# A change to a kernel

A Trainium2 kernel in Tile. Each change is traced through the code before it is run; then its result is given, and at the end why.

## The inputs

From the reference program:

~~~python
kernel_name = 'mk_conv_seq_d2_conv_nchw256_6d8f5b'
~~~

The reference program's inputs, by name, type and shape:

~~~text
x: float32 [4, 256, 64, 64]
L0_conv_wq: float32 [32, 256]
L0_conv_bq: float32 [32]
L0_conv_wk: float32 [32, 256]
L0_conv_bk: float32 [32]
L0_conv_wv: float32 [256, 256]
L0_conv_bv: float32 [256]
L0_conv_gamma: float32 [1]
L1_conv_gn1_w: float32 [256]
L1_conv_gn1_b: float32 [256]
L1_conv_f_w: float32 [96, 256]
L1_conv_f_b: float32 [96]
L1_conv_v_w: float32 [96, 256]
L1_conv_v_b: float32 [96]
L1_conv_proj_w: float32 [256, 96]
L1_conv_proj_b: float32 [256]
L1_conv_sim_alpha: float32 []
L1_conv_sim_beta: float32 []
L1_conv_ls1: float32 [256]
L1_conv_gn2_w: float32 [256]
L1_conv_gn2_b: float32 [256]
L1_conv_mlp_w1: float32 [1024, 256]
L1_conv_mlp_b1: float32 [1024]
L1_conv_mlp_w2: float32 [256, 1024]
L1_conv_mlp_b2: float32 [256]
L1_conv_ls2: float32 [256]
L1_conv_dw_w: float32 [256]
L1_conv_dw_g: float32 [256]
L1_conv_dw_b: float32 [256]
L1_conv_dw_m: float32 [256]
L1_conv_dw_v: float32 [256]
L1_conv_pw_w: float32 [256, 256]
L1_conv_pw_g: float32 [256]
L1_conv_pw_b: float32 [256]
L1_conv_pw_m: float32 [256]
L1_conv_pw_v: float32 [256]
~~~

## The kernel

This version passes the check below. Parts that the changes do not touch are left out, as marked.

~~~python
from contextlib import ExitStack
import concourse.bass as bass
import concourse.tile as tile
from concourse import mybir
from concourse.masks import make_identity
from concourse._compat import with_exitstack
F32 = mybir.dt.float32
F32R = mybir.dt.float32r
AF = mybir.ActivationFunctionType
ALU = mybir.AluOpType
AX = mybir.AxisListType
P = 128
B, C, H, W = 4, 256, 64, 64
N = H * W
KC = C // P
NB = 512
NBLK = N // NB
XT = 1024
D = 32
HEADS, HD = 4, 24
ED = HEADS * HD
HID = 4 * C
GN_EPS = 1e-5
# ... lines 24 to 30 stand in the diff
PAIR = slice(B11, B12 + 1), slice(B21, B22 + 1, 3)
PC = [
    "gn1_w", "gn1_b", "gn2_w", "gn2_b", "ls1", "proj_b", "ls2", "mlp_b2",
    "dw_w", "dw_g", "dw_b", "dw_m", "dw_v", "pw_g", "pw_b", "pw_m", "pw_v",
]
PV = {"b1": 0, "f_b": 8, "bq": 9, "bk": 10, "alpha": 11, "beta": 12, "gamma": 13}
NPV = 14
K_H4, K_H64, K_BD, K_POOL = 0, 4, 68, 164
NK = 676
@with_exitstack
def attention_then_cluster_block(
    ctx: ExitStack,
    tc: tile.TileContext,
    x: bass.AP,
    wqk: bass.AP,
    wv: bass.AP,
    wfv: bass.AP,
    wproj: bass.AP,
    w1: bass.AP,
    w2: bass.AP,
    wpw: bass.AP,
    pc: bass.AP,
    pv: bass.AP,
    bv: bass.AP,
    v_b: bass.AP,
    consts: bass.AP,
    out: bass.AP,
):
    nc = tc.nc
    PSUM = bass.MemoryType.PSUM
    const = ctx.enter_context(tc.tile_pool(name="const", bufs=1))
    big = ctx.enter_context(tc.tile_pool(name="big", bufs=1))
    spool = ctx.enter_context(tc.tile_pool(name="spool", bufs=3 + SLOTS))
    swap = ctx.enter_context(tc.tile_pool(name="swap", bufs=1))
    work = ctx.enter_context(tc.tile_pool(name="work", bufs=2))
    small = ctx.enter_context(tc.tile_pool(name="small", bufs=2))
    ps_s = ctx.enter_context(tc.tile_pool(name="ps_s", bufs=2, space=PSUM))
    ps_a = ctx.enter_context(tc.tile_pool(name="ps_a", bufs=1, space=PSUM))
    ps_m = ctx.enter_context(tc.tile_pool(name="ps_m", bufs=2, space=PSUM))
    dram = ctx.enter_context(tc.tile_pool(name="dram", bufs=2, space=bass.MemoryType.DRAM))
    def everywhere(dst, rows, name):
        d = dram.tile([NB], F32, tag="row", name=f"row_{name}")
        nc.sync.dma_start(out=d.rearrange("(a b) -> a b", b=D), in_=rows)
        nc.sync.dma_start(out=dst, in_=d.partition_broadcast(P))
    def load_x(b, t, dma=nc.sync):
        xb = x[b].rearrange("(k p) h w -> p k (h w)", p=P)
        xt = spool.tile([P, KC, XT], F32, tag="s", name=f"x_{b}_{t}")
        for k in range(KC):
            dma.dma_start(out=xt[:, k, :], in_=xb[:, k, t * XT : (t + 1) * XT])
        return xt
# ... lines 81 to 95 left out
    for r in range(RG):
# ... lines 97 to 113 left out
    def load_mix(b):
        own_w["mix"] = swap.tile([P, KC, 2, 2 * ED + 32], F32, tag="mix", name=f"mix_{b}")
        for f in range(2):
            nc.sync.dma_start(
                out=own_w["mix"][:, :, f, 16 : 16 + 2 * ED],
                in_=wfv.rearrange("(k p) m -> p k m", p=P),
            )
# ... lines 121 to 123 left out
    def load_rest():
        load_mix("first")
# ... lines 126 to 141 left out
    nc.vector.tensor_tensor(left, ident, avg, ALU.subtract)
# ... lines 143 to 164 left out
    def load_mlp(b):
        w1_s = own_w["w1"] = swap.tile([P, KC, HID], F32, tag="w1", name=f"w1_{b}")
        w2_s = own_w["w2"] = swap.tile([P, HID // P, C], F32, tag="w2", name=f"w2_{b}")
        nc.sync.dma_start(out=w1_s, in_=w1.rearrange("(k p) m -> p k m", p=P))
        nc.sync.dma_start(out=w2_s, in_=w2.rearrange("(k p) m -> p k m", p=P))
        own_w["q"] = [
            w1_s[:, k, h * HID // 2 : (h + 1) * HID // 2] for k in range(KC) for h in range(2)
        ]
    def turn_mlp():
        _, w_cd, _, w_d = own_w["q"]
        nc.gpsimd.tensor_tensor(w_cd, w_cd, w_d, ALU.add)
        nc.gpsimd.tensor_scalar(w_d, w_d, -1.0, None, ALU.mult)
    def derived():
# ... lines 178 to 180 left out
        ):
# ... lines 182 to 184 left out
            nc.vector.tensor_tensor(e, par(b_), e, ALU.subtract)
# ... lines 186 to 192 left out
        for k in range(KC):
            nc.tensor.transpose(
                tps[:ED, k * P : (k + 1) * P], own_w["mix"][:, k, 0, 16 : 16 + ED], ident
# ... lines 196 to 232 left out
    def attention(b, xs, ys):
        own = {}
        stats = small.tile([P, 2 * NBLK, 6], F32, tag="stats", name=f"st1_{b}")
        cells = small.tile([P, KC, NBLK, 4], F32, tag="cells", name=f"cells_{b}")
        qs, ks, slots, mxs, accs, tops, rdens, ts = {}, {}, {}, {}, {}, {}, {}, {}
        def projected(which, i, ps):
            col = 1 if which == "k" else 0
            for k in range(KC):
                for r in range(RG):
# ... lines 242 to 248 left out
        def halves_of(which, i, hi, lo, ps, dma=nc.sync):
            col = 1 if which == "k" else 0
            if which not in own:
                own[which] = dram.tile([NBLK // RG, P, 4, NB], F32, tag=which, name=f"{which}_{b}")
            bias = bqk_s[:, col : col + 1]
            nc.scalar.activation(hi, ps, AF.Identity, bias=bias)
            nc.vector.scalar_tensor_tensor(
                lo, ps, bias, hi.bitcast(F32), ALU.add, ALU.subtract
            )
            rows = own[which][i]
            for c in range(4):
                part = hi if c in ((0, 2) if which == "k" else (0, 1)) else lo
                dma.dma_start(out=rows[:, c], in_=part.bitcast(F32))
        def stacked(which, nb):
            i, r = divmod(nb, RG)
            return own[which][i, r * D : (r + 1) * D].rearrange("d c n -> (d c) n")
        def staged(name, which, dma=nc.sync):
            st = spool.tile([P, 4, NB], F32R, tag="s", name=f"st_{b}_{name}")
            ps = ps_s.tile([P, 2, NB], F32, tag="s", name=f"pr_{b}_{name}")
            for j, (w, i) in enumerate(which):
                projected(w, i, ps[:, j])
            for j, (w, i) in enumerate(which):
                halves_of(w, i, st[:, 2 * j], st[:, 2 * j + 1], ps[:, j], dma)
        def halved(which, i):
            ps = ps_m.tile([P, NB], F32, tag="m", name=f"{which}p_{b}_{i}")
            parts = [
                big.tile([P, NB], F32R, tag="k", bufs=2, name=f"hl{j}_{which}_{b}_{i}")
                for j in range(2)
            ]
            projected(which, i, ps)
            halves_of(which, i, *parts, ps)
        vps = {}
        def v_half(i):
            if i == 0:
                own["v"] = big.tile([P, N // P, C], F32, tag="v", name=f"v_{b}")
            if i % 2 == 0:
                vps[0] = ps_m.tile([P, 2, C], F32, tag="m", name=f"vp_{b}_{i // 2}")
            o = (i * P) % XT
            for k in range(KC):
                nc.tensor.matmul(
                    vps[0][:, i % 2, :],
                    xs[i * P // XT][:, k, o : o + P],
                    wv_s[:, k, :],
                    start=(k == 0),
                    stop=(k == KC - 1),
                )
            if i % 2:
                nc.scalar.copy(own["v"][:, i - 1 : i + 1, :], vps[0])
        def v_pair(i):
            v_half(2 * i)
            v_half(2 * i + 1)
        def q_block(nb):
            qs[nb] = work.tile([P, NB], F32R, tag="q", name=f"q_{b}_{nb}")
            nc.sync.dma_start(out=qs[nb].bitcast(F32), in_=stacked("q", nb))
        def k_unit(u):
            g = u % GRP
            ks[u] = big.tile([P, NB], F32R, tag="k", bufs=2, name=f"k_{b}_{u}")
            nc.sync.dma_start(out=ks[u].bitcast(F32), in_=stacked("k", g))
        def begun(u):
# ... lines 308 to 314 stand in the diff
        def products(u, h):
            sc = ps_s.tile([P, 2, NB], F32, tag="s", name=f"sc_{b}_{u}_{h}")
            k_s = ks[u]
            for r in range(2):
                nc.tensor.matmul(
                    sc[:, r, :],
                    k_s[:, (2 * h + r) * P : (2 * h + r + 1) * P],
                    qs[u // GRP],
                    start=True,
                    stop=True,
                )
            return sc
        def tiles(t):
            return t.rearrange("p r (h n) -> p r h n", h=2)
        def kept(u, h, sc):
            nc.scalar.copy(slots[u][:, PAIR[h]].rearrange("p h r n -> p r h n"), tiles(sc))
        def half(u, h):
            nb, g = divmod(u, GRP)
            if h == 0:
                begun(u)
            sc = products(u, h)
            kept(u, h, sc)
            top = tops[nb]
            if g:
                return lambda: nc.vector.tensor_tensor(top, sc, top, ALU.max)
            if h:
                first = slots[u][:, PAIR[0]].rearrange("p h r n -> p r h n")
                return lambda: nc.vector.tensor_tensor(tiles(top), tiles(sc), first, ALU.max)
            return lambda: None
        def score(u, hooks=None, later=None):
            if hooks is None:
                for h in range(2):
                    half(u, h)()
                return
            begun(u)
            nb, g = divmod(u, GRP)
            s, top = slots[u], tops[nb]
            scs = [products(u, h) for h in range(2)]
            kept(u, 0, scs[0])
            hooks.append(lambda: kept(u, 1, scs[1]))
            def tile_of(h, i):
                return s[:, PAIR[h], i]
            def top_of(i):
                return top[:, i].rearrange("p (h n) -> p h n", h=2)
            for h in range(1 if g == 0 else 0, 2):
                for i in range(2):
                    later.append(
                        lambda h=h, i=i: nc.vector.tensor_tensor(
                            top_of(i), tile_of(0, i) if g == 0 else top_of(i), tile_of(h, i), ALU.max
                        )
                    )
        def fold(nb):
            top = tops[nb]
            nc.vector.tensor_tensor(top[:, 0], top[:, 0], top[:, 1], ALU.max)
        def across(nb, tag="w2"):
            top = tops.pop(nb)
            tp = ps_m.tile([P, 4, P], F32, tag="m", name=f"tt_{b}_{nb}")
            for j in range(4):
                nc.tensor.transpose(tp[:, j, :], top[:, 0, j * P : (j + 1) * P], ident)
            mx = small.tile([P, 4], F32, tag="mx", name=f"mx_{b}_{nb}")
            nc.vector.tensor_reduce(mx, tp, AX.X, ALU.max)
            dg = work.tile([P, 4, P], F32, tag=tag, bufs=1, name=f"dg_{b}_{nb}")
            nc.vector.tensor_tensor(
                dg,
                ident.unsqueeze(1).to_broadcast([P, 4, P]),
                mx.unsqueeze(2).to_broadcast([P, 4, P]),
                ALU.mult,
# ... lines 382 to 391 stand in the diff
                low[:, :16], flipped.rearrange("p (c n) -> p c n", n=D), AX.X, op
            )
            yield
            four = low[:D, D : D + 64].rearrange("p (r c) -> p r c", r=4)
            for r in range(4):
                copy(four[:, r], low[r * D : (r + 1) * D, :16])
            yield
            one = low[:D, 3 * D : 4 * D]
            nc.vector.tensor_reduce(
                one[:, :16], low[:D, D : D + 64].rearrange("p (r c) -> p c r", r=4), AX.X, op
            )
            yield one
        def rows(one, low, dst, name):
            nc.vector.transpose(low[:D, :D], one)
            everywhere(dst, low[:16, :D], name)
# ... lines 407 to 416 stand in the diff
            own["hold"] = ps_s.tile([P, 2, NB], F32, tag="s", name=f"hold_{b}")
            nc.tensor.matmul(
                own["hold"][:, 0], ones, dg.rearrange("p j n -> p (j n)"), start=True, stop=True
            )
        def exps(u):
            s = slots[u]
            mb = own["hold"][:, 0].rearrange("p (h n) -> p h n", h=2).unsqueeze(2)
            for j in range(2):
                sh = s[:, PAIR[j]]
                nc.vector.tensor_tensor(sh, sh, mb.to_broadcast([P, 2, 2, QW]), ALU.subtract)
            if u % GRP < SEVEN:
                b12 = own["hold"][:, 1].rearrange("p (r n) -> p r n", r=2)
                nc.scalar.activation(b12, s[:, B12], AF.Exp)
                nc.scalar.activation(s[:, B11], s[:, B11], AF.Exp)
            else:
                nc.scalar.activation(s[:, PAIR[0]], s[:, PAIR[0]], AF.Exp)
            nc.scalar.activation(s[:, PAIR[1]], s[:, PAIR[1]], AF.Exp)
        def plus(out, x, y, op=ALU.add):
            nc.gpsimd.tensor_tensor(out, x, y, op)
        def factors(u):
            nb, g = divmod(u, GRP)
            s = slots[u]
            if g == 0:
                accs[nb] = work.tile([P, 2, 2, QW], F32, tag="acc", bufs=1, name=f"acc_{b}_{nb}")
            one, both = accs[nb][:, 0], accs[nb][:, 1]
            if g >= SEVEN:
                if g == SEVEN:
                    plus(both, both, one, ALU.subtract)
                for acc, q in ((both, B11), (one, B12), (both, B21), (one, B22)):
                    plus(acc, acc, s[:, q])
                return
            b12 = own["hold"][:, 1].rearrange("p (r n) -> p r n", r=2).unsqueeze(1)
            t31[u] = work.tile([P, 2, 2, QW], F32, tag="t13", name=f"t13_{b}_{u}")
            t4s[u] = work.tile([P, 2, QW], F32, tag="t4", bufs=1, name=f"t4_{b}_{u}")
            nc.vector.tensor_tensor(
                t31[u], s[:, B11 : B22 + 1 : 2], b12.to_broadcast([P, 2, 2, QW]), ALU.add
            )
            plus(s[:, B12], t31[u][:, 1], s[:, B11])
            plus(t4s[u], s[:, B12], s[:, B21])
            if g == 0:
                plus(both, s[:, B12], s[:, B21])
            else:
                plus(one, t31[u - 1][:, 1] if g == 1 else one, t31[u][:, 1])
                plus(both, both, t4s[u])
        def left(g):
            v = own["v"][:, RG * g : RG * (g + 1)].rearrange("p (j r) (h n) -> p j h r n", j=2, h=2)
            return v[:, 0, 0], v[:, 1, 0], v[:, 0, 1], v[:, 1, 1]
        def sums(g):
            if "sums" not in own:
                own["sums"] = [
                    spool.tile([P, GRP, 2, P], F32, tag="s", name=f"sum{j}_{b}") for j in range(3)
                ]
            a11, a12, a21, a22 = left(g)
            s2, s3, s4 = (t[:, g] for t in own["sums"])
            return [
                lambda: plus(s3, a21, a11, ALU.subtract),
                lambda: plus(a21, a22, a21, ALU.subtract),
                lambda: plus(s2, a21, a11),
                lambda: plus(s4, a12, s2, ALU.subtract),
            ]
        def weigh(u, av, part):
            g, s = u % GRP, slots[u]
            if g >= SEVEN:
                c = part // 2
                for t in (0, 1) if part % 2 == 0 else (2, 3):
                    apart = c == 1 and g == SEVEN and t == 0
                    for h in (slice(0, 1), slice(1, 2)) if apart else (slice(0, 2),):
                        nc.tensor.matmul(
                            av[2 + c].rearrange("p (h n) -> p h n", h=2)[:, h],
                            own["v"][:, RG * g + t, c * P : (c + 1) * P],
                            s[:, PAIR[t // 2], t % 2][:, h],
                            start=False,
                            stop=(g == GRP - 1 and t == RG - 1),
                        )
                return
            a11, a12, a21, a22 = left(g)
            s2, s3, s4 = (t[:, g] for t in own["sums"])
            terms = {
                1: (0, 0, a11, s[:, B11]),
                5: (0, 1, a21, t31[u][:, 0]),
                7: (1, 1, s3, t31[u][:, 1]),
                2: (2, 0, a12, s[:, B21]),
                6: (1, 0, s2, s[:, B12]),
                4: (3, 0, a22, t4s[u]),
                3: (2, 1, s4, s[:, B22]),
            }
            for i in ((1, 5), (7, 2), (6, 4), (3,))[part]:
                bank, half_, a, t = terms[i]
                for r in range(2):
                    nc.tensor.matmul(
                        av[bank][:, half_ * QW : (half_ + 1) * QW],
                        a[:, r],
                        t[:, r],
                        start=(g == 0 and r == 0 and i in (1, 7, 2, 4)),
                        stop=(g == SEVEN - 1 and r == 1 and i in (5, 6)),
                    )
        def gather(nb):
            acc = accs.pop(nb)
            rdens[nb] = work.tile([P, NB], F32, tag="rden", bufs=1, name=f"rden_{b}_{nb}")
            for h in range(2):
                plus(rdens[nb][:, h * QW : (h + 1) * QW], acc[:, 1 - h, 0], acc[:, 1 - h, 1])
        def clear(nb, av):
            t = ts[nb] = work.tile([P, 4, QW], F32, tag="t", bufs=1, name=f"t_{b}_{nb}")
            def two(bank):
                return bank.rearrange("p (h n) -> p h n", h=2)
            nc.scalar.activation(t[:, ::3], two(av[0]), AF.Identity, scale=pvc("gamma"))
            nc.scalar.activation(t[:, 1:3], two(av[1]), AF.Identity, scale=pvc("gamma"))
            plus(t[:, 1], t[:, 1], t[:, 0], ALU.subtract)
# ... lines 525 to 537 stand in the diff
            low = few[:, 2]
            flipped = few[:, 3:].rearrange("p a n -> p (a n)")
            steps = reduced(rdens[nb], flipped, low, ALU.add, nc.scalar.copy)
            next(steps)
            yield
            next(steps)
            yield
            one = next(steps)
            nc.vector.reciprocal(one[:, :16], one[:, :16])
            rows(one, low, rdens[nb], f"rd_{b}_{nb}")
            yield
        def over(nb):
            rden = rdens[nb].rearrange("p (h n) -> p h n", h=2).unsqueeze(2)
            return rden.to_broadcast([P, 2, 2, QW])
        def leave(nb):
            t = ts[nb].rearrange("p (h k) n -> p h k n", h=2)
# ... lines 554 to 563 stand in the diff
            ys.append(load_x(b, i))
        def back(i):
            t = own["back", i] = spool.tile([P, KC, XT], F32, tag="s", name=f"tb_{b}_{i}")
            nc.sync.dma_start(out=t, in_=own["t"][i].rearrange("p k b n -> p k (b n)"))
        def join(y, t, k):
            nc.vector.scalar_tensor_tensor(y, y, gbv[:, k : k + 1], t, ALU.add, ALU.add)
        def add(i):
            t = own.pop(("back", i))
            for k in range(KC):
                join(ys[i][:, k], t[:, k], k)
        def add_one(nb):
            t = ts.pop(nb)
            for k in range(KC):
                y = block(ys, k, nb).rearrange("p (h n) -> p h n", h=2)
                join(y, rows_of(t, k), k)
        def seen(nb):
            for c in range(KC):
                nc.vector.bn_stats(stats[:, 2 * nb + c, :], block(ys, c, nb))
        def pooled(nb):
            o = (nb % 2) * NB
            nc.vector.tensor_reduce(
                cells[:, :, nb, :],
                ys[nb // 2][:, :, o : o + NB].rearrange("p k (h a w) -> p k a h w", h=8, a=4),
                AX.XY,
                ALU.add,
            )
        units = NBLK * GRP
        dgs, t31, t4s = {}, {}, {}
        def alone():
            table(AF.Identity)
            for i in range(3):
                v_pair(i)
            staged("first", (("k", 0), ("q", 0)))
            k_unit(0)
            q_block(0)
            q_block(1)
            for i in range(3, 8):
                v_pair(i)
            for g in range(4):
                for f in sums(g):
                    f()
            for u in range(GRP):
                if u == 0:
                    staged("second", (("k", 1), ("q", 1)))
                hooks, maxima = [], []
                score(u, hooks, maxima)
                for f in hooks + maxima:
                    f()
                v_pair(u + GRP)
                if u % 2 and 4 + u // 2 < SEVEN:
                    for f in sums(4 + u // 2):
                        f()
                if u == 3:
                    load_rest()
            fold(0)
            dgs["dg"] = across(0)
            spread(0, dgs["dg"])
            exps(0)
            factors(0)
            score(GRP)
        def maximum():
            dgs["dg"] = across(0, "t")
        def first():
            spread(0, dgs["dg"])
# ... lines 628 to 642 stand in the diff
                todo.append(half(p, h))
                if h and p % GRP == GRP - 1:
# ... lines 645 to 662 stand in the diff
                        f()
# ... lines 664 to 688 stand in the diff
                weigh(u, av, 1)
# ... lines 690 to 714 stand in the diff
            two = ps_s.tile([P, 2, NB], F32, tag="s", name=f"den_{b}_{nb}")
            den, inv = two[:, 0], two[:, 1]
            for j in range(4):
                nc.tensor.matmul(
                    den[j * D : (j + 1) * D, :P],
                    ones[:, :D],
                    rdens[nb][:, j * P : (j + 1) * P],
# ... lines 722 to 728 stand in the diff
            for j in range(4):
                nc.tensor.matmul(
                    inv[:, j * P : (j + 1) * P],
                    ident[:, j * D : j * D + 1].to_broadcast([P, P]),
                    rec,
                    start=True,
                    stop=True,
                )
            nc.scalar.copy(rdens[nb], inv)
            fill(6)
            t = ts[nb].rearrange("p (h k) n -> p h k n", h=2)
            nc.vector.tensor_tensor(t, t, over(nb), ALU.mult)
            add_one(nb)
            seen(nb)
            return stats, cells, lambda: pooled(nb)
        parts = Parts()
        parts.ys, parts.alone, parts.weighting = ys, alone, weighting
        parts.factors, parts.sums = factors, [lambda g=g, i=i: sums(g)[i]() for g in range(SEVEN) for i in range(4)]
        parts.score, parts.fold, parts.q_block, parts.k_unit = score, fold, q_block, k_unit
        parts.maximum, parts.first, parts.exps = maximum, first, exps
        parts.projections = [lambda i=i: v_half(i) for i in range(N // P)]
        for i, f in (
            (27, lambda: halved("q", 1)),
            (20, lambda: halved("k", 1)),
            (14, lambda: halved("q", 0)),
            (13, lambda: halved("k", 0)),
        ):
            parts.projections[i:i] = [f]
        return parts
    h64_q = h64[:ED].rearrange("p (q h m) -> p q h m", q=4, h=HEADS)
    def cluster(b, ys, stats, cells, rest, fill, gelu, nxt, maxima, turn):
        pool = small.tile([P, KC, 4, 4], F32, tag="pool", bufs=1, name=f"pool_{b}")
        def pooling():
            rows = cells.rearrange("p k (r two) a -> p k r two a", two=2)
            nc.vector.tensor_tensor(pool, rows[:, :, :, 0], rows[:, :, :, 1], ALU.add)
            nc.vector.tensor_scalar(pool, pool, 1.0 / 256, None, ALU.mult)
        ga, gb = group_norm(b, "gn1", stats, fill, rest, pooling)
        xns, mix = {}, own_w["mix"]
        def norm(nb):
            xns[nb] = xn = work.tile(
                [P, KC, NB], F32, tag=("t", "acc")[nb % 2], bufs=1, name=f"xn1_{b}_{nb}"
            )
            for k in range(KC):
                dst = xn[:, k, :].rearrange("p (f h w) -> p f h w", f=2, h=8)
                src = block(ys, k, nb).rearrange("p (h f w) -> p f h w", h=8, f=2)
                a, s = ga[:, k : k + 1], gb[:, k : k + 1]
                if nb < 2 and k == 0:
                    nc.vector.tensor_scalar(dst, src, a, s, ALU.mult, ALU.add)
                else:
# ... lines 778 to 783 left out
        for k in range(KC):
            nc.tensor.matmul(
                pcen[:ED, :16],
                mix[:, k, 0, 16 : 16 + ED],
# ... lines 788 to 801 left out
        scr = work.tile([P, 2 * NB], F32, tag="top", bufs=1, name=f"scr_{b}")
# ... lines 803 to 827 left out
        for f, o in enumerate((0, 16 + 2 * ED)):
            nc.vector.tensor_tensor(
                mix[:, :, :, o : o + 16],
# ... lines 831 to 838 left out
        vf = [
            spool.tile([P, 2, 4, 2 * ED], F32, tag="s", name=f"vf_{b}_{i}") for i in range(4)
# ... lines 841 to 845 left out
        sim = spool.tile([P, 8, 4, 32], F32, tag="s", name=f"sim_{b}")
# ... lines 847 to 886 left out
        def heads(nb):
            fh, o = nb // 4, nb % 4
            f = vf[nb // 2][:, nb % 2, :, :ED]
            (nc.gpsimd if nb < NBLK - 1 else nc.vector).tensor_tensor(f, f, f, ALU.mult)
# ... lines 891 to 896 left out
        for nb in range(NBLK):
            fh, o = nb // 4, nb % 4
            if 1 < nb + 1 < NBLK:
# ... lines 900 to 902 left out
            xn = xns.pop(nb)
            ps = ps_s.tile([P, 2, 2, C], F32, tag="s", name=f"fv_{b}_{nb}")
            for j in range(4):
                g = j // 2
                for k in range(KC):
                    nc.tensor.matmul(
                        ps[:, g, j % 2, : 2 * ED + 16],
                        xn[:, k, j * P : (j + 1) * P],
                        mix[:, k, fh, 16 * g : 16 * g + 2 * ED + 16],
# ... lines 912 to 943 left out
        heads(NBLK - 1)
# ... lines 945 to 962 left out
        nc.scalar.copy(sums, agg_p[:, :ED])
# ... lines 964 to 967 left out
        def turned(hb):
# ... lines 969 to 975 left out
            nc.scalar.copy(sim_t[:, hb], tp)
# ... lines 977 to 997 left out
        nc.scalar.copy(g_s, gp[:, :C])
        fill(1)
        stats2 = small.tile([P, 2 * NBLK, 6], F32, tag="stats", name=f"st2_{b}")
        pieces = {}
        def seen(hb, c):
            for q in range(4):
                nc.vector.bn_stats(stats2[:, 4 * q + 2 * hb + c, :], pieces[hb, c, q])
# ... lines 1005 to 1043 left out
        seen(0, 0)
# ... lines 1045 to 1048 left out
        seen(0, 1)
        seen(1, 0)
        seen(1, 1)
# ... lines 1052 to 1059 left out
        copies.pop()()
        return stats2
    def late_block(b, y, gab):
        nb = NBLK - 1
        ob = out[b].rearrange("(k p) h w -> p k (h w)", p=P)
        held = {}
        def begin():
            held["x"] = spool.tile([P, 2, KC, NB], F32, tag="s", name=f"xl_{b}")
            held["y"] = spool.tile([P, 2, KC, NB], F32, tag="s", name=f"yl_{b}")
            for k in range(KC):
                nc.gpsimd.tensor_copy(held["y"][:, 0, k], y[k])
                nc.scalar.activation(
                    held["x"][:, 0, k],
                    y[k],
                    AF.Identity,
                    scale=gab[:, k : k + 1],
                    bias=gab[:, KC + k : KC + k + 1],
                )
            x = held["x"]
            nc.gpsimd.tensor_tensor(x[:, 1, 0], x[:, 0, 0], x[:, 0, 1], ALU.subtract)
        def hidden(j):
            return held["h", j // 4][:, j % 4]
        def first(j, k):
            if k == 0:
                if j % 4 == 0:
                    held["h", j // 4] = spool.tile([P, 4, NB], F32, tag="s", name=f"hl_{b}_{j}")
                held["p"] = ps_m.tile([P, NB], F32, tag="m", name=f"hlp_{b}_{j}")
            x = held["x"]
            nc.tensor.matmul(
                held["p"],
                own_w["w1"][:, k, j * P : (j + 1) * P],
# ... lines 1091 to 1099 left out
        def second(j, c):
            if j == 0:
                held["a", c] = ps_m.tile([P, NB], F32, tag="m", name=f"mol_{b}_{c}")
            nc.tensor.matmul(
                held["a", c],
                own_w["w2"][:, j, c * P : (c + 1) * P],
# ... lines 1106 to 1109 left out
            if j == HID // P - 1:
# ... lines 1111 to 1120 left out
                if c:
                    x = held["x"]
                    nc.gpsimd.tensor_tensor(held["y"][:, 1, 0], x[:, 1, 0], x[:, 1, 1], ALU.subtract)
# ... lines 1124 to 1147 left out
        return begin, todo, gelu
    h_n = HID // P // 2
    def quarters_w2():
        t = own_w["w2"]
        return t[:, :h_n, :P], t[:, h_n:, :P], t[:, :h_n, P:], t[:, h_n:, P:]
    def turn_w2(b, kept):
        a11, _, a21, a22 = quarters_w2()
        w7 = work.tile([P, h_n, P], F32, tag="rden", bufs=1, name=f"w2_7_{b}")
        nc.gpsimd.tensor_tensor(w7, a21, a11, ALU.subtract)
        s1 = work.tile([P, h_n, P], F32, tag="q", name=f"w2_1_{b}") if kept else a21
        nc.gpsimd.tensor_tensor(s1, a21, a22, ALU.subtract)
        s2 = work.tile([P, h_n, P], F32, tag="q", name=f"w2_2_{b}")
        nc.gpsimd.tensor_tensor(s2, s1, a11, ALU.subtract)
        return s1, s2, w7
    def mlp(b, ys, stats2, fill, nxt, blocks, turned, maxima):
        W_A, W_CD, W_B, W_D = own_w["q"]
        w2_s = own_w["w2"]
# ... lines 1165 to 1170 left out
        nc.gpsimd.tensor_tensor(w_abcd, W_CD, W_A, ALU.subtract)
        nc.gpsimd.tensor_tensor(w_bac, w_abcd, W_D, ALU.add)
        nc.gpsimd.tensor_tensor(w_bcd, W_B, w_abcd, ALU.subtract)
        few = swap.tile([P, h_n + 3, P], F32, tag="mix", name=f"w2_3_{b}")
        w3_s, (pw_bcd, pw_bac, pw_abcd) = few[:, :h_n], (few[:, h_n + i] for i in range(3))
# ... lines 1176 to 1182 left out
        def norm(nb, eng):
            pairs[nb] = pr = spool.tile([P, 2, KC, NB], F32, tag="s", name=f"xn2_{b}_{nb}")
# ... lines 1185 to 1193 left out
            def parts():
                rest = factors(eng, pr[:, 0], pr[:, 1])
                scaled(0)
                if nb == 0:
                    next(rest)
                scaled(1)
                yield
                yield from rest
            rest = parts()
            next(rest)
# ... lines 1204 to 1206 left out
        def last(nb, beside, eng):
            zs = pairs.pop(nb)
            eng.tensor_tensor(zs[:, 0, 1], zs[:, 1, 0], zs[:, 1, 1], ALU.subtract)
# ... lines 1210 to 1234 left out
        def factors(eng, src, dst):
            e, f, g, h = quarters(src)
            t2, t4, t3, _ = quarters(dst)
            yield eng.tensor_tensor(f, f, e, ALU.subtract)
            yield eng.tensor_tensor(t2, h, f, ALU.subtract)
            yield eng.tensor_tensor(t3, e, t2, ALU.subtract)
            yield eng.tensor_tensor(t4, t2, g, ALU.subtract)
        def left_factors():
            yield nc.gpsimd.tensor_tensor(pw_abcd, pw_q[1], pw_q[0], ALU.subtract)
            yield nc.gpsimd.tensor_tensor(pw_bac, pw_abcd, pw_q[3], ALU.add)
            yield nc.gpsimd.tensor_tensor(pw_bcd, pw_q[2], pw_abcd, ALU.subtract)
        for _ in norm(0, nc.vector):
# ... lines 1247 to 1249 left out
        def second(nb, acc, hs, j):
            for i, c in ((0, 0), (1, 0), (1, 1), (0, 1)):
                jj = j + h_n * i
                yield nc.tensor.matmul(
# ... lines 1254 to 1259 left out
        def second_by_seven(nb, acc, hs, j, own, ahead):
            h1, h2, h3, h4 = quarters(hs)
            one, end = j == 0, j == h_n - 1
# ... lines 1263 to 1267 left out
            if j == 1:
                next(own, None)
            yield q(x, 1, w3_s, h4, one)
            nc.gpsimd.tensor_tensor(h4, h2, h4, ALU.add)
            nc.gpsimd.tensor_tensor(h2, h2, h1, ALU.subtract)
            yield q(x, 0, a12_s, h3, stop=end)
            yield q(y, 0, a11_s, h1, one, end)
            nc.gpsimd.tensor_tensor(h1, h1, h4, ALU.subtract)
# ... lines 1276 to 1278 left out
            if j == 1:
                for _ in own:
# ... lines 1281 to 1284 left out
            yield q(z, 0, w7_s, h4, one)
            yield q(z, 1, s1_s, h2, stop=end)
            yield q(w, 0, s2_s, h1, one)
            yield q(w, 1, a22_s, h3, stop=end)
        def early(nb, acc):
            yb = block(ys, 0, nb)
            nc.scalar.copy(quarters(pairs[nb][:, 1])[0], acc[1][:, :HB])
            nc.vector.scalar_tensor_tensor(yb, acc[0], par("ls2", 0), yb, ALU.mult, ALU.add)
        def first(nb, j, todo, slots, meanwhile=lambda: None):
# ... lines 1294 to 1303 left out
        def pointwise(nb):
            zs = pairs.pop(nb)
            outs, spent = quarters(zs[:, 1]), quarters(zs[:, 0])
            dst = outs[0], spent[0], spent[2], outs[3]
            def done(i, src):
# ... lines 1309 to 1313 left out
            seven(f"{nb}_pw", ws, zs[:, 1], zs[:, 0], dst, done, iter(()), (0,) * 4)
        def seven(n, ws, src, sums, dst, act, todo, slots, meanwhile=lambda: None):
# ... lines 1316 to 1321 left out
            def plus(dst, ps, term):
                nc.vector.tensor_tensor(dst, ps, term, ALU.add)
                if drips:
                    drips.pop(0)()
            def mo(i):
                for _ in range(slots[i]):
                    next(todo, None)
# ... lines 1329 to 1335 left out
            nc.scalar.copy(h1, p)
# ... lines 1337 to 1361 left out
        def finish(nb, acc):
# ... lines 1363 to 1379 left out
            own = pairs[nb][:, 1]
            d1, d2, d3, d4 = quarters(own)
# ... lines 1382 to 1387 left out
            drips.append(lambda: scaled(y0, own[:, 0], 0))
# ... lines 1389 to 1399 left out
        def hook():
            while hooks:
                hooks.pop(0)()
        def rest():
            if maxima:
                maxima.pop(0)()
        acc, todo, slots = None, iter(()), (0,) * 4
        own = ahead = iter(())
        at = {(u, 3): u for u in range(1, 7)} | {(7, 2): 7}
        if blocks < NBLK:
            at |= {(6, 1): 6, (6, 2): 7}
            del at[6, 3]
        for nb in range(blocks):
            end = nb == blocks - 1
            for j in range(4):
# ... lines 1415 to 1425 left out
                if nxt and nb:
                    for _ in range(2 if j == 0 else 1):
                        if nxt.sums:
                            nxt.sums.pop(0)()
                if j == 0:
# ... lines 1431 to 1441 left out
                    elif nxt:
                        nc.sync.dma_start(
                            out=a21_s, in_=w2.rearrange("(k p) m -> p k m", p=P)[:, :h_n, P:]
                        )
                        nxt.q_block(1)
                elif j == 1:
# ... lines 1448 to 1450 left out
                    if not end:
                        ahead = norm(nb + 1, nc.gpsimd)
                        if nb:
                            own = factors(nc.gpsimd, pairs[nb - 1][:, 1], pairs[nb - 1][:, 0])
                        else:
                            own = left_factors()
                elif j == 2 and nb and not end:
                    pointwise(nb - 1)
                scored = nxt and (nb, j) in at
                if scored:
                    copies = []
                    nxt.score(at[nb, j], copies, maxima)
                    copies.pop()()
# ... lines 1464 to 1466 left out
                else:
                    todo = second_by_seven(nb, acc, hs, j, own, ahead)
# ... lines 1469 to 1471 left out
                    elif j == 2 and nb:
                        slots = (3, 1, 0, 3)
        for _ in range(2):
            next(todo)
# ... lines 1476 to 1481 left out
        for _ in todo:
# ... lines 1483 to 1490 left out
        if blocks < NBLK:
            y = []
            for k in range(KC):
                y.append(work.tile([P, NB], F32, tag=f"w{k}", bufs=1, name=f"y_{b}_{k}"))
                nc.gpsimd.tensor_copy(y[k], block(ys, k, NBLK - 1))
# ... lines 1496 to 1498 left out
    def filler(todo):
        def fill(n):
            for _ in range(min(n, len(todo))):
                todo.pop(0)()
        return fill
    with tc.manual_schedule():
# ... lines 1505 to 1507 left out
        for b in range(B):
            xs1 = []
            nxt = attention(b + 1, xs1, []) if b + 1 < B else None
            def next_x():
                if nxt:
                    xs1.append(load_x(b + 1, len(xs1)))
            begin, todo, gelu = late or (
# ... lines 1515 to 1519 left out
            stats, cells, rest = here.weighting(
                next_x, fill, (lambda: None) if b else derived, begin
# ... lines 1522 to 1529 left out
            late = mlp(b, here.ys, stats2, fill, nxt, NBLK - (b == B - 2), turned, maxima)
            here = nxt
def _laid_out(i):
# ... lines 1533 to 1562 left out
    return {
# ... lines 1564 to 1568 left out
        "w1": T(l1["mlp_w1"]),
        "w2": T(l1["mlp_w2"]),
# ... lines 1571 to 1577 left out
def kernel(**inputs):
# ... lines 1579 to 1587 left out
    args.append(nc.dram_tensor("out_0", (B, C, H, W), F32, kind="ExternalOutput").ap())
# ... lines 1589 to 1592 left out
~~~

## The check

Each version is built for the chip and then run in the instruction-level simulator with its race detector on. The run must end, and the outputs must be finite and agree with the reference within bounds. A version can fail by a data race, a semaphore race, a deadlock, NaN or inf, wrong values, a read of memory that it has not written, or a refusal by the build. The simulator fills memory that was never written with NaN and refuses most reads of bytes that still belong to an earlier tile. Tile gives a tile its slot at its first write; tiles of one tag take their slots in the order in which the code first writes them, while other ready work may be reordered; a deadlock over slots is found when the kernel is built.

## Change 1, to the kernel above

~~~diff
--- before.py
+++ after.py
@@ -24,7 +24,7 @@
 BN_EPS = 1e-3
 L2_EPS = 1e-12
 RG, GRP = 4, N // NB
-LEAD, SLOTS = 10, 10
+LEAD, SLOTS = 11, 10
 SEVEN = 7
 QW = NB // 2
 B21, B11, B12, B22 = range(4)
@@ -308,7 +308,9 @@
             nb, g = divmod(u, GRP)
             if u + 1 < units:
                 k_unit(u + 1)
-            pool, tag = (swap, "w1") if u % (SLOTS + 1) == SLOTS else (spool, "s")
+            pool, tag = {SLOTS: (swap, "w1"), SLOTS + 1: (swap, "w2")}.get(
+                u % (SLOTS + 2), (spool, "s")
+            )
             slots[u] = pool.tile([P, 4, 2, QW], F32, tag=tag, name=f"s_{b}_{u}")
             if g == 0:
                 tops[nb] = work.tile([P, 2, NB], F32, tag="top", bufs=1, name=f"top_{b}_{nb}")
@@ -382,10 +384,10 @@
             )
             return dg
         def spare():
-            if "w2" not in own:
-                own["w2"] = swap.tile([P, 7, P], F32, tag="w2", name=f"few_{b}")
-                nc.gpsimd.memset(own["w2"][:, :3], 0.0)
-            return own["w2"]
+            if "few" not in own:
+                own["few"] = swap.tile([P, 7, P], F32, tag="mix", name=f"few_{b}")
+                nc.gpsimd.memset(own["few"][:, :3], 0.0)
+            return own["few"]
         def reduced(src, flipped, low, op, copy=nc.vector.tensor_copy):
             nc.vector.transpose(flipped, src)
             nc.vector.tensor_reduce(
@@ -407,10 +409,15 @@
         def highest(nb):
             top = tops.pop(nb)
             low = spare()[:, nb % 2]
-            *_, one = reduced(top[:, 0], top[:, 1], low, ALU.max)
+            steps = reduced(top[:, 0], top[:, 1], low, ALU.max, nc.scalar.copy)
+            next(steps)
+            yield
+            next(steps)
+            yield
+            one = next(steps)
             mb = work.tile([P, NB], F32, tag="w2", bufs=1, name=f"mr_{b}_{nb}")
             rows(one, low, mb, f"mx_{b}_{nb}")
-            return mb
+            yield mb
         def known(mb):
             nc.scalar.copy(own["hold"][:, 0], mb)
         def spread(nb, dg):
@@ -525,13 +532,15 @@
             plus(t[:, 3], t[:, 1], t[:, 3], ALU.subtract)
             plus(t[:, 1], t[:, 1], t[:, 2])
             plus(t[:, 2], t[:, 2], t[:, 3])
-        def complete(nb, av):
+        def complete(nb, av, c):
             t = ts[nb]
             for dst, src, op in (
-                (t[:, ::3], av[2].rearrange("p (h n) -> p h n", h=2), ALU.add),
-                (t[:, 1], av[3][:, :QW], ALU.subtract),
-                (t[:, 2], av[3][:, QW:], ALU.add),
-            ):
+                ((t[:, ::3], av[2].rearrange("p (h n) -> p h n", h=2), ALU.add),),
+                (
+                    (t[:, 1], av[3][:, :QW], ALU.subtract),
+                    (t[:, 2], av[3][:, QW:], ALU.add),
+                ),
+            )[c]:
                 nc.vector.scalar_tensor_tensor(dst, src, pvc("gamma"), dst, ALU.mult, op)
         def total(nb):
             few = spare()
@@ -554,10 +563,10 @@
             nc.gpsimd.tensor_tensor(t, t, over(nb), ALU.mult)
             if "t" not in own:
                 own["t"] = dram.tile([NBLK // 2, P, KC, 2, NB], F32, tag="t", name=f"att_{b}")
-            if nb < NBLK - 2:
-                t = ts.pop(nb)
-                for k in range(KC):
-                    nc.sync.dma_start(out=own["t"][nb // 2][:, k, nb % 2], in_=rows_of(t, k))
+        def sent(nb):
+            t = ts.pop(nb)
+            for k in range(KC):
+                nc.sync.dma_start(out=own["t"][nb // 2][:, k, nb % 2], in_=rows_of(t, k))
         def rows_of(t, k):
             return t[:, ::3] if k == 0 else t[:, 1:3]
         def load(i):
@@ -628,15 +637,12 @@
         at = {}
         def due_at(u, part, p, h):
             at.setdefault((u, part), []).append((p, h))
-        for u in range(6, units - LEAD):
-            due_at(u, 0, u + LEAD, 0)
-            due_at(u, 2, u + LEAD, 1)
-        for i in range(8 if b else 7):
-            q = (14 * i + 10) // 5, (14 * i + 17) // 5
-            if not b:
-                q = 3 * i + 2, (6 * i + 7) // 2
+        for p in range(GRP + (b == 0), units):
+            i = p - GRP - (b == 0)
+            q = ((14 * i + 10) // 5, (14 * i + 17) // 5) if b else (3 * i + 2, (6 * i + 7) // 2)
             for h in range(2):
-                due_at(*divmod(q[h], RG), GRP + i + (b == 0), h)
+                at_least = max(RG * (p - LEAD), RG * 6 if p >= 2 * GRP else 0) + 2 * h
+                due_at(*divmod(max(q[h], at_least), RG), p, h)
         def due(u, part):
             todo = []
             for p, h in at.get((u, part), ()):
@@ -645,18 +651,20 @@
                     todo.append(lambda nb=p // GRP: fold(nb))
             return todo
         def weighting(next_x, fill, early, begin):
-            mb, av, den = None, None, iter(())
+            mb, av, den, peak = None, None, iter(()), iter(())
             def tail(u):
                 for at_u, f in (
-                    (units - 10, lambda: (load(0), back(0))),
-                    (units - 9, lambda: load(1)),
-                    (units - 8, lambda: (add(0), back(1), load(2))),
-                    (units - 7, lambda: (seen(0), pooled(0), seen(1), load(3))),
-                    (units - 6, lambda: (pooled(1), add(1), back(2))),
-                    (units - 5, lambda: (seen(2), pooled(2), next_x(), next_x())),
-                    (units - 4, lambda: (seen(3), pooled(3), add(2), load_mix(b), next_x(), b == B - 1 and load_mlp(b))),
-                    (units - 3, lambda: (seen(4), pooled(4), seen(5), add_one(6), next_x(), begin())),
-                    (units - 2, lambda: (pooled(5), seen(6), pooled(6), b < B - 1 and load_mlp(b))),
+                    (units - 11, lambda: (load(0), back(0))),
+                    (units - 10, lambda: load(1)),
+                    (units - 9, lambda: (add(0), back(1), load(2))),
+                    (units - 8, lambda: (seen(0), pooled(0), seen(1), load(3))),
+                    (units - 7, lambda: (pooled(1), add(1), back(2))),
+                    (units - 6, lambda: (seen(2), pooled(2))),
+                    (units - 5, lambda: (seen(3), pooled(3), add(2), next_x(), next_x())),
+                    (units - 4, lambda: (seen(4), pooled(4), load_mix(b), next_x())),
+                    (units - 4, lambda: b == B - 1 and load_mlp(b)),
+                    (units - 3, lambda: (seen(5), pooled(5), add_one(6), next_x(), begin())),
+                    (units - 2, lambda: (seen(6), pooled(6), b < B - 1 and load_mlp(b))),
                     (units - 1, lambda: b == B - 1 and turn_mlp()),
                 ):
                     if u == at_u:
@@ -664,25 +672,36 @@
             for u in range(units):
                 nb, g = divmod(u, GRP)
                 more = nb + 1 < NBLK
+                ripe = more and g == (5 if nb else 6)
                 if g == 0:
-                    av = [
+                    done, av = av, [
                         pool.tile([P, NB], F32, tag=tag, name=f"av{c}_{b}_{nb}")
                         for c, (pool, tag) in enumerate(
                             ((ps_a, "a0"), (ps_a, "a1"), (ps_m, "m"), (ps_m, "m"))
                         )
                     ]
                 maxima = due(u, 0)
-                if g == SEVEN:
-                    clear(nb, av)
                 if g == GRP - 1:
                     gather(nb)
                     if more:
                         known(mb)
+                if g == SEVEN:
+                    clear(nb, av)
                 if g + 1 < GRP or more:
                     exps(u + 1)
                 for f in maxima:
                     f()
-                next(den, None)
+                if nb and g == 0:
+                    complete(nb - 1, done, 1)
+                elif nb and g == 1:
+                    den = total(nb - 1)
+                    next(den)
+                elif nb and g == 2:
+                    next(den)
+                elif ripe:
+                    peak = highest(nb + 1)
+                    next(peak)
+                    next(peak)
                 weigh(u, av, 0)
                 for f in due(u, 1):
                     f()
@@ -690,25 +709,26 @@
                 maxima = due(u, 2)
                 if g + 1 < GRP or more:
                     factors(u + 1)
+                if ripe:
+                    mb = next(peak)
                 for f in maxima:
                     f()
                 weigh(u, av, 2)
                 for f in due(u, 3):
                     f()
                 if nb and g == 1:
-                    den = total(nb - 1)
                     next(den)
-                if nb and g == 4:
+                elif nb and g == 4:
                     leave(nb - 1)
-                if g == GRP - 3 and more:
-                    mb = highest(nb + 1)
+                elif nb and g == 5 and nb < NBLK - 1:
+                    sent(nb - 1)
                 weigh(u, av, 3)
                 if u == 1:
                     early()
                 if g == 3 and nb + 2 < NBLK:
                     q_block(nb + 2)
-                if g == GRP - 1 and more:
-                    complete(nb, av)
+                if g == GRP - 1:
+                    complete(nb, av, 0)
                 tail(u)
             nb = NBLK - 1
             table(AF.Sqrt)
@@ -722,7 +742,7 @@
                     start=True,
                     stop=True,
                 )
-            complete(nb, av)
+            complete(nb, av, 1)
             fill(2)
             rec = work.tile([P, P], F32, tag="top", bufs=1, name=f"rec_{b}_{nb}")
             nc.vector.reciprocal(rec, den[:, :P])
~~~

### Trace

1. Hunks in order.
 - `LEAD` 10→11; `SLOTS` stays 10, so `spool` keeps 13 buffers.
 - `begun`: residue 10 of `u % 12` uses swap `w1`, residue 11 uses swap `w2`.
 - `spare`: `few` moves from swap `w2` to swap `mix`.
 - `highest`: becomes a generator with ACT copies.
 - `complete`: split in two by `c` (av[2], then av[3]).
 - `leave`: the DRAM stores move to `sent`.
 - `at`: one loop over p, clamped by `at_least`.
 - `tail`: most entries move one unit earlier.
 - Weighting loop: `done`, `ripe`, `peak`, explicit `next(den)`, `gather` before `clear`.
 - Epilogue: `complete(nb, av, 1)`.

2. Sizes. A score slot is 4·2·256·4 = 8192 B. The `w2` weights are 8·256·4 = 8192 B, and so is `w1`. `few` is 7·128·4 = 3584 B; `mix` is 2·2·224·4 = 3584 B. No tag grows.

3. Steady spool count. Unit p = u+11 starts at (u,0), after `weigh(u-1, av, 3)`. Live units are then u..u+11. Twelve consecutive residues hold ten spool units, and three `sum` tiles make 13. Swap reuse: unit 22 starts at u=11, after unit 10 was weighed; unit 23 starts at u=12, after unit 11. This closes.

4. First trips. For b=0, units 0..8 exist with three sums, 12 tiles. p=9 falls at quarter 2, (0,2), making 13. p=10 is at (1,1) in `w1`; p=11 is at (2,0) in `w2`. For b>0, p=8 is at (0,2) and p=11 at quarter 10, (2,2), after the preceding `mlp` finished with `w2_s`. The late block looks up `own_w["w1"]` and `own_w["w2"]` when called, and those are reloaded at u=60 for b=B-1.

5. Tail spool count. Units 58 and 59 sit in swap.
 - End of u=53: units 54..63 use 8, sums 3, y0 and back0: 13.
 - u=54: 7+3+y0,y1,back0 = 13.
 - u=55: `add(0)` frees back0; 6+3+3+1 = 13.
 - u=56: 5+3+4+1 = 13.
 - u=57: 4+3+4+1 = 12.
 - u=59: 4+3+4+2 = 13.
 - u=60: 3+3+4+3 = 13.
 - u=61: 2+3+4+4 = 13; for the last b, `begin` adds 2 instead, 11.

 `load_mlp` at u=60 or 62 follows `weigh(59)`. Closed.

6. Is `mix` free when `few` takes it? For b=0, `mix_first` is printed as read in `derived`, called at `if u == 1`. `few` is first written at u=6 by the memset in `spare`. For b>0 the last holder is the `w2_3` tile of the preceding `mlp`. `few` is last used by the third step of `total(6)` at u=58; `load_mix(b)` comes at u=60. The remaining lines of `derived` are left out, but its call precedes u=6. Every `few` region is covered: `[:, :3]` by the memset, `[:, 3:]` by the transpose in `reduced`.

7. `highest` needs a folded top. For b=0, p=15 is at quarters 20 and 21, so `fold(1)` runs at (5,1); for b>0 they are 21 and 23, so at (5,3). `ripe` is u=6. For nb≥1, p=8nb+15 has its second half at (8nb+4,2), and `ripe` is 8nb+5. `top` has one buffer: the next top is first written by the h=1 maximum of p=8nb+16 at (8nb+5,2), run after `mb = next(peak)`. For block 2 the clamp `RG * 6` puts it at (6,2). Closed.

8. Generator counts. `peak`: two nexts in part 0, and the third yields `mb`, which `known(mb)` reads at g=7. `den`: g=1 part 0, g=1 part 3, g=2 part 0, three in all, matching the three yields; `leave` is at g=4. The ACT copies shift by whole 32-partition groups, as the scalar copies of `total` do, and both operands are SBUF.

9. Can two halves fall in one part? For b=0, p=16: max(23,24)=24 and max(24,26)=26. p=17 has i=8: 26 and 27. So (6,2) holds (16,1) and (17,0). `ps_s` has two buffers, one held by `hold`, so the sc of (17,0) needs the slot of (16,1), whose DVE maximum appears later in the code. Is this a cycle?

10. Follow it. PE stops at `products(17, 0)` and ACT at `kept(17, 0)`. The release needs `kept(16, 1)`, earlier on ACT, and the DVE maximum. Before that maximum, `factors(7)` has g=7 and issues only gpsimd work on already exponentiated data. The third `peak` step is DVE plus DMAs, reading copies issued on ACT in part 0. The maximum also needs the slot of top[1], freed by `highest` step 1. `k_unit(18)` waits only for `products(16, 1)`. Nothing that the release needs waits on PE's blocked instruction, so there is no cycle.

11. Would the builder accept a first write placed ahead of the releasing access? The check statement allows other ready work to be reordered. The kernel before the change has the same shape: at the end of u=54, units 55..63 (9) plus 3 sums plus `load(0)` and `back(0)` make 14 for 13 buffers, with the release in later code. Its DMA waits without a cycle. That supports step 10, though it concerns DMA rather than PE.

12. Other collisions: b=0 continues 29,30 / 32,34 / 36,38. For b>0 the quarters run 2,3,4,6,7,9,10,11,13,14,16,17,18,20,21,23,24,26,27,28,30,31,32,34,36,38. None coincide. `q_block(2)` at u=3 precedes p=16 at u=6.

13. `complete` split. av[2] is read at g=7 after the last weigh. av[3] is read through `done` at the next g=0, before `weigh(u, av, 0)`. The new av[2] is first written in part 1 and av[3] in part 2, so both `m` slots drain. c=0 touches `t[:, ::3]` and c=1 touches rows 1 and 2, each once; nb=7 gets c=1 in the epilogue. Each instruction has one PSUM tensor input, within the VectorE limit that the Trainium skill's PSUM page states.

14. `sent` and ts. `sent(nb-1)` at g=5 for nb=1..6 covers 0..5; the last is at u=53, before `back(2)` at 57. ts[6] goes to `add_one(6)` at 61, before `clear(7)` at 63. ts and rdens have one buffer each, and each is free by g=5. `gather` before `clear` touches different tiles.

15. Statistics: seen and pooled cover 0..6, each after its add: 0,1 after u=55; 2,3 after 57; 4,5 after 59; 6 after 61.

16. Weighing: no wrong data path was found. The riskiest new access is the second sc write at (6,2) of b=0, closed by the DVE maximum that depends on nothing behind PE. A stricter slot rule in the builder is the remaining risk, as a deadlock. The forecast is a pass.

Verdict before the run: it passes the check (chance of passing: 82 in 100).

### Result

The version passed the check. It also gave the right result on a Trainium2 chip.

## Why change 1 passed

A near version deadlocked:

~~~text
DeadlockException: Deadlock detected!
Tile top_0_2_793 (needed by I-808, InstTensorTensor from kernel.py::344) is waiting for a slot of tag 'top' of pool 'work' (bufs=1); all of that tag's slots are held by top_0_1_502.
Tile sc_0_17_0_828 (needed by I-829, InstMatmult from kernel.py::321) is waiting for a slot of tag 's' of pool 'ps_s' (bufs=2); all of that tag's slots are held by hold_0_485, sc_0_16_1_800.
If the tiles on a line above must be live at the same time, raise bufs= for their tag or give some of them another tag.
  line 1608, in kernel: with tile.TileContext(nc) as tc:
~~~

From that version to this one:

~~~diff
--- before.py
+++ after.py
@@ -642,5 +642,6 @@
             q = ((14 * i + 10) // 5, (14 * i + 17) // 5) if b else (3 * i + 2, (6 * i + 7) // 2)
             for h in range(2):
-                due_at(*divmod(max(q[h], RG * (p - LEAD) + 2 * h), RG), p, h)
+                at_least = max(RG * (p - LEAD), RG * 6 if p >= 2 * GRP else 0) + 2 * h
+                due_at(*divmod(max(q[h], at_least), RG), p, h)
         def due(u, part):
             todo = []
~~~

The fragile place is tag `top`, which has `bufs=1`. The first write of block 2's top is the maximum of `half(16, 1)`, and it needs the slot of block 1's top. The first step of `highest(1)` frees that slot by reading `top[:, 0]` and `top[:, 1]`. For nb=0 `ripe` holds at g=6, and in part 0 the code runs `for f in maxima: f()` before `peak = highest(nb + 1)`.

In the near version with b=0, p=16 gets quarters max(23, 20)=23 and max(24, 22)=24. `half(16, 1)` therefore falls at (6,0), and its DVE maximum comes ahead of the DVE reads that free `top_0_1`. `tc.manual_schedule()` makes VectorE issue its instructions in the order of the code, so neither can proceed. The message names this pair: `top_0_2_793`, needed by I-808, waits for the slot held by `top_0_1_502`. I-829 is a consequence: `sc_0_16_1_800` stays held because its reader is the blocked maximum, and `hold_0_485` has the other slot.

`RG * 6 if p >= 2 * GRP else 0` gives quarters 24 and 26. The maximum then runs at (6,2), after `mb = next(peak)`. The rule comes from the code and the queue order, and the message confirms it.

The trace in hindsight. The forecast was right. Step 7 decided it: it found the single `top` buffer, placed `highest(1)` at u=6 and named `RG * 6` as what moves the first maximum of block 2 to (6,2). Step 16 ranks the sc write of unit 17 as the riskiest access; the near run's first line is about `top`, and its sc wait follows from that. The pass settles the doubt of steps 9 to 11: (16,1) and (17,0) do share (6,2), and the build accepts it because the releasing maximum waits on nothing behind PE. Steps 4 and 6 lean on left-out parts of `mlp` and `derived`.

To carry over. When score units of a later block are scheduled earlier, check for each block that the first write to a one-buffer running maximum comes, on the in-order VectorE queue, after the last reads of the previous block's maximum, including the first block where `ripe` comes at a different unit.
